# A change to a kernel

A Trainium2 kernel in raw Bass. Each change is traced through the code before it is run; then its result is given, and at the end why.

## The inputs

From the reference program:

~~~python
kernel_name = 'mk_adj_preln_d2_adj_256_f80b5d'
_drawn_inputs = setup_inputs
def setup_inputs(seed: int = 0):
    np.random.seed(seed)
    _w = jnp.asarray
    def _rec_inputs():
        import jax
        import jax.numpy as jnp
        _gk = jax.random.key(seed)
        x = -0.0005146 + 1 * jax.random.normal(jax.random.fold_in(_gk, 1), (8, 2048, 256), jnp.float32)
        _a = jax.random.bernoulli(jax.random.fold_in(_gk, 2), 0.0078125, (8, 2048, 2048))
        adj = _a.astype(jnp.int32)
        return x, adj
    x, adj = _rec_inputs()
    def _L0_gnn_setup():
        import jax, jax.numpy as jnp
        import numpy as np
        B, N, C, OUT, S = (4, 2048, 256, 256, 25)
        DENSITY = 0.008
        key = jax.random.key(seed)
        kA, kX, kW = jax.random.split(key, 3)
        A = jax.random.bernoulli(kA, DENSITY, (B, N, N)).astype(jnp.int32)
        X = jax.random.normal(kX, (B, N, C), dtype=jnp.float32)
        W = jax.random.normal(kW, (2 * C, OUT), dtype=jnp.float32) * np.float32(1.0 / np.sqrt(2 * C))
        b = jnp.zeros((OUT,), dtype=jnp.float32)
        return {'A': A, 'X': X, 'W': W, 'b': b}
    _L0_gnn_all = _L0_gnn_setup()
    _L0_gnn_in = {k: v for k, v in _L0_gnn_all.items() if k in ('W', 'b', )}
    del _L0_gnn_all
    def _L1_gnn_setup():
        import jax, jax.numpy as jnp
        import numpy as np
        B, N, D = (8, 1024, 256)
        H, HO = (4, 64)
        T = 5
        NEG = -1000000000.0
        EPS = 1e-06
        key = jax.random.key(seed)
        ks = jax.random.split(key, 6)
        nodes_embed = jax.random.normal(ks[0], (B, N, D), dtype=jnp.float32)
        node_adj = jax.random.randint(ks[1], (B, N, N), 0, T + 1)
        W = jax.random.normal(ks[2], (H, D, HO), dtype=jnp.float32) * (1.0 / np.sqrt(D))
        a_src = jax.random.normal(ks[3], (H, T, HO), dtype=jnp.float32) * 0.1
        a_dst = jax.random.normal(ks[4], (H, T, HO), dtype=jnp.float32) * 0.1
        bias = jnp.zeros((H, HO), dtype=jnp.float32)
        ln_gamma = jnp.ones((H, HO), dtype=jnp.float32)
        ln_beta = jnp.zeros((H, HO), dtype=jnp.float32)
        return {'nodes_embed': nodes_embed, 'node_adj': node_adj, 'W': W, 'a_src': a_src, 'a_dst': a_dst, 'bias': bias, 'ln_gamma': ln_gamma, 'ln_beta': ln_beta}
    _L1_gnn_all = _L1_gnn_setup()
    _L1_gnn_in = {k: v for k, v in _L1_gnn_all.items() if k in ('W', 'a_src', 'a_dst', 'bias', 'ln_gamma', 'ln_beta', )}
    del _L1_gnn_all
    return {
        "x": x,
        "adj": adj,
        "L0_gnn_W": _L0_gnn_in["W"],
        "L0_gnn_b": _L0_gnn_in["b"],
        "L1_gnn_W": _L1_gnn_in["W"],
        "L1_gnn_a_src": _L1_gnn_in["a_src"],
        "L1_gnn_a_dst": _L1_gnn_in["a_dst"],
        "L1_gnn_bias": _L1_gnn_in["bias"],
        "L1_gnn_ln_gamma": _L1_gnn_in["ln_gamma"],
        "L1_gnn_ln_beta": _L1_gnn_in["ln_beta"],
    }
def setup_inputs(seed=0):
    import zlib
    import numpy as np
    out = dict(_drawn_inputs(seed))
    spreads = {'L0_gnn_b': (0.0, 0.1),
     'L1_gnn_bias': (0.0, 0.1),
     'L1_gnn_ln_gamma': (1.0, 0.2),
     'L1_gnn_ln_beta': (0.0, 0.1)}
    factors = {'L1_gnn_a_src': 5.538, 'L1_gnn_a_dst': 2.91}
    for name, (base, spread) in spreads.items():
        noise = np.random.default_rng([zlib.crc32(name.encode()), seed]).standard_normal(out[name].shape)
        drawn = base * np.exp(spread * noise) if base else spread * noise
        out[name] = jnp.asarray(drawn.astype(out[name].dtype))
    for name, factor in factors.items():
        out[name] = (out[name] * factor).astype(out[name].dtype)
    return out
~~~

## The kernel

This version passes the check below. Parts that the changes do not touch are left out, as marked.

~~~python
from contextlib import ExitStack
import numpy as np
import concourse.bass as bass
from concourse import mybir
ALU = mybir.AluOpType
ACT = mybir.ActivationFunctionType
AX_X = mybir.AxisListType.X
F32 = mybir.dt.float32
BF16 = mybir.dt.bfloat16
I32 = mybir.dt.int32
U32 = mybir.dt.uint32
P = 128
B, N, C = 8, 2048, 256
S = 25
H, E = 4, 64
T = 5
NT = N // P
# ... lines 18 to 27 left out
V = 2 * E + 2
# ... lines 29 to 32 left out
NQ = NT // Q
NB = B * NT
UNITS = B * NQ * H
D, DR = 7, 4
AHEAD, BEHIND = 3, 2
FACTORS, VALUES, EDGES = NT + 2, NT + 3, NT + 4
VOFF = 5
STEPS = range(-1, UNITS + EDGES + 2)
class Chain:
# ... lines 42 to 50 left out
    def ready(self):
        free(self.eng, self.sem, self.last)
# ... lines 53 to 55 left out
def free(eng, sem, n):
    if n > 0:
        eng.wait_ge(sem, n)
def over(ap, axis, shape):
    return ap.unsqueeze(axis).to_broadcast(shape)
def graph_layers(nc, x, adj, w0, b0, w1, a_src, a_dst, bias1, gamma1, beta1, c_ident, c_bits, c_base, c_bit, c_ofs, out):
    with ExitStack() as ctx:
# ... lines 63 to 80 left out
        table = scratch("table", (B * ROWS, C))
        maskT_d = scratch("maskT_d", (B, NT, P, NT, P), BF16)
        x1_d = scratch("x1_d", (B, NT, P, C))
        hp_d = scratch("hp_d", (B, NT, P, H * (E + 1)))
        src_d = scratch("src_d", (B, H, N))
        table_g = table.rearrange("(b r) c -> b r c", b=B)
# ... lines 87 to 147 left out
        eBB = sb("eBB", [P, NT, H, 2])
# ... lines 149 to 151 left out
        vf = [flat[:, i * H * V:(i + 1) * H * V].rearrange("p (a v) -> p a v", v=V) for i in range(3)]
# ... lines 153 to 162 left out
        zero_b = hq[0:B].rearrange("p t h v -> p (t h v)")[:, 0:C]
        hpl = [sb(f"hpl{i}", [P, H, E + 1]) for i in range(4)]
# ... lines 165 to 201 left out
        dT_ps, dd_ok, db_ps, exp_in, exp_ok = sem("dT_ps"), sem("dd_ok"), sem("db_ps"), sem("exp_in"), sem("exp_ok")
        hpl_in = [sem(f"hpl_in{i}") for i in range(4)]
        whole_ok, first_ok, rest_ok, second_ok, val_ok = (sem("whole_ok"), sem("first_ok"), sem("rest_ok"),
                                                          sem("second_ok"), sem("val_ok"))
# ... lines 206 to 222 left out
        def tile_at(k):
            return k if 0 <= k < NB else None
        def unit_at(u):
            return u if 0 <= u < UNITS else None
        def batch_at(j, offset):
            b, rest = divmod(j - offset, NT)
            return b if rest == 0 and 0 <= b < B else None
        def value_at(j, s, offset):
            b, t = divmod((j - VALUES) * NT + s - VOFF - offset, NT * NT)
            return b * NT + t if t < NT and 0 <= b < B else None
        def table_quarter(j, s, offset):
            g = j * NT + s - offset
            if g < 0:
                c, rest = divmod(g + NT, NT // NQ)
            else:
                c, rest = divmod(g, NT // 2)
                c += NQ
            return c if rest == 0 and 0 <= c < B * NQ else None
# ... lines 241 to 267 left out
        def whole_run(block):
            @block.sync
            def _(sp):
# ... lines 271 to 287 left out
                def load_adj(k, hf):
                    free(sp, mask_ok, 2 * k + hf - 1)
                    sp.dma_start(adj_h[hf][:], adj[k // NT, k % NT * P:(k % NT + 1) * P, hf * (N // 2):(hf + 1) * (N // 2)])\
                      .then_inc(adj_in[hf], 16)
                def load_hx(k):
                    b, r = divmod(k, NT)
                    if r == 0:
                        wait_table(sp, b)
                    free(sp, x1_out[k % 4], k // 4 * 16)
                    free(sp, h1_ok, k - 3)
# ... lines 298 to 305 left out
                def store_projected(k):
                    b, r = divmod(k, NT)
# ... lines 308 to 310 left out
                def load_values(n):
                    b, t = divmod(n, NT)
# ... lines 313 to 315 left out
                    free(sp, whole_ok, n - 3)
                    sp.dma_start(hpl[n % 4][:].rearrange("p h v -> p (h v)"), hp_d[b, t]).then_inc(hpl_in[n % 4], 16)
                def load_mask(q, t):
                    k = q * Q + t
                    sp.wait_ge(mT_out[k % 2], (k // 2 + 1) * 16)
                    free(sp, gt_used, (q - 1) * H * NT)
                    sp.dma_start(maskq[q % 2][:, t], maskT_d[k // NT, k % NT]).then_inc(maskq_in[q % 2], 16)
                def load_src(u):
                    b, q, h = u // (NQ * H), u // H % NQ, u % H
                    if u % (NQ * H) == 0:
                        for stored in e_out:
                            sp.wait_ge(stored, (b + 1) * NT // 2 * 16)
                    free(sp, relu_ok, (u - 1) * NT)
                    sp.dma_start(srcb[h % 2][:], src_d[b, h, q * Q * P:(q + 1) * Q * P].partition_broadcast(P))\
                      .then_inc(srcb_in[h % 2], 16)
                def load_x1(q):
                    b, r = divmod(q, NQ)
                    if q == 0:
                        wait_table(sp, B - 1)
                    if r == 0:
                        for stored in x1_out:
                            sp.wait_ge(stored, (b + 1) * NT // 4 * 16)
                    free(sp, out_st[q % 2], q // 2 * 16)
                    sp.dma_start(outq[q % 2][:], x1_d[b, r * Q:(r + 1) * Q].rearrange("t p c -> p t c")).then_inc(xq_in, 16)
                def load_projected(q):
                    b, r = divmod(q, NQ)
                    if q == 0:
                        sp.wait_ge(zero_out, 16)
                    free(sp, hq_used, q * H)
                    sp.dma_start(hq[:].rearrange("p t h v -> p t (h v)"),
                                 hp_d[b, r * Q:(r + 1) * Q].rearrange("t p c -> p t c")).then_inc(hq_in, 16)
                def store_out(q):
                    b, r = divmod(q, NQ)
                    sp.wait_ge(unit_done, (q + 1) * H)
                    sp.dma_start(out[b, r * Q * P:(r + 1) * Q * P, :].rearrange("(t p) c -> p t c", p=P), outq[q % 2][:])\
                      .then_inc(out_st[q % 2], 16)
                def rows_of(ap, c):
                    g, q = divmod(c, NQ)
                    return ap[g, q * Q * P:(q + 1) * Q * P, :].rearrange("(t p) c -> p t c", p=P)
                def load_x0(c):
                    free(sp, x0_out[c % 2], c // 2 * 16)
                    sp.dma_start(x0[c % 2][:], rows_of(x, c)).then_inc(x0_in[c % 2], 16)
                def store_table(c):
                    sp.wait_ge(x0_relu, (c + 1) * Q)
                    sp.dma_start(rows_of(table_g, c), x0[c % 2][:]).then_inc(x0_out[c % 2], 16)
                for j in STEPS:
                    i = j + 1
                    for s in range(NT):
                        c = table_quarter(j, s, 8)
                        if c is not None:
                            store_table(c)
                        c = table_quarter(j, s, 0)
                        if c is not None:
                            load_x0(c)
                        if j == -1 and s == 0:
                            load_small()
                            for hf in range(2):
                                load_adj(0, hf)
                        if j == -1 and s == 5:
                            load_weights()
                            sp.wait_ge(const_ok, 2)
                            sp.dma_start(table_g[:, N, :], zero_b).then_inc(zero_out, 16)
                        if s == 0 and tile_at(i - 4) is not None:
                            store_projected(i - 4)
                        if value_at(j, s, -3) is not None:
                            load_values(value_at(j, s, -3))
                        q, r = divmod(j - (EDGES - Q), H)
                        if s in (4, 10) and r < 2 and 0 <= q < B * NQ:
                            load_mask(q, 2 * r + s // 10)
                        if s == 1 and unit_at(j - EDGES + 1) is not None:
                            load_src(j - EDGES + 1)
                        u = unit_at(j - EDGES)
                        if s == 2 and u is not None and u % H == 0:
                            load_x1(u // H)
                        if s in (4, 8) and tile_at(i + 1) is not None:
                            load_adj(i + 1, s // 8)
                        v = unit_at(j - EDGES - 2)
                        if s == 6 and v is not None and v % H == H - 1:
                            store_out(v // H)
                        if s == 7 and tile_at(i - 3) is not None:
                            store_x1(i - 3)
                        if s == 9 and u is not None and u % H == 0:
                            load_projected(u // H)
                        if s == 11 and tile_at(i) is not None:
                            store_mask(i)
                        if s == 12 and tile_at(i - 1) is not None:
                            load_hx(i - 1)
                for stored in out_st:
# ... lines 404 to 409 stand in the diff
                    if k % NT == 0:
                        wait_table(pool, b)
                    pool.wait_ge(idx_ok, k + 1)
                    for g in range(NR):
                        free(pool, red_ok, 2 * ((k - 1) * NR + g + 1) if k else 0)
                        for i, s in enumerate(GROUPS[g]):
                            pool.indirect_dma_start(
# ... lines 417 to 422 stand in the diff
                link = Chain(dve, dve_c, fresh=True).link
                top, rows, norm, quarter = (Chain(dve, dve_c) for _ in range(4))
                def first_neighbours(k, piece):
                    top.ready()
                    if piece == 0:
                        dve.wait_ge(keys_ok, k + 1)
                        top.done(v.scalar_tensor_tensor(key[:], kps[:, 0:NG], 0.0, base[:], ALU.is_gt, ALU.mult))
                    elif piece == 1:
                        v.tensor_tensor(key[:], key[:], kps[:, 0:NG], ALU.add).then_inc(bytes_ok, 1)
                        dve.wait_ge(bytes_ok, k + 1)
                    elif piece < 9:
                        r, replace = divmod(piece - 2, 2)
                        eight = k32[:, 8 * r:8 * r + 8]
                        if replace:
                            top.done(v.match_replace(out=key[:], in_to_replace=eight, in_values=key[:], imm_value=0.0))
                        else:
                            top.done(v.max(eight, key[:]))
                    elif piece == 9:
                        top.done(v.tensor_copy(ki[:], k32[:, 0:S]))
                    elif piece == 10:
                        v.tensor_scalar(b8[:], ki[:], 8, 3, ALU.logical_shift_right, ALU.logical_shift_left)
                        top.done(v.tensor_tensor(an[:], over(ki[:], 2, [P, S, GB]), over(bitc[:], 1, [P, S, GB]),
                                                 ALU.bitwise_and))
                    elif piece == 11:
                        top.done(v.tensor_tensor(cand[:].rearrange("p (s g) -> p s g", s=S), over(b8[:], 2, [P, S, GB]),
                                                 over(ofsc[:], 1, [P, S, GB]), ALU.subtract))
                    elif piece == 12:
                        top.done(v.scalar_tensor_tensor(cand[:], an[:].rearrange("p s g -> p (s g)"), 0.0,
                                                        cand[:], ALU.is_gt, ALU.mult))
                    elif piece < 20:
                        r, replace = divmod(piece - 13, 2)
                        eight = c32[:, 8 * r:8 * r + 8]
                        if replace:
                            top.done(v.match_replace(out=cand[:], in_to_replace=eight, in_values=cand[:], imm_value=0.0))
                        else:
                            top.done(v.max(eight, cand[:]))
                    else:
                        v.tensor_scalar(idx[k % 2][:], c32[:, 0:S], -1.0, float(k // NT * ROWS + N), ALU.mult, ALU.add)\
                         .then_inc(idx_ok, 1)
                        if k == 0:
                            top.done(v.tensor_copy(degmin[:], c32[:, 0:1]))
                        else:
                            top.done(v.tensor_tensor(degmin[:], degmin[:], c32[:, 0:1], ALU.min))
                def take_max(k, g, half):
                    if half == 0:
                        for s in GROUPS[g]:
                            dve.wait_ge(g_in[s], (k + 1) * 16)
                    c = slice(half * P, (half + 1) * P)
                    v.tensor_reduce(part[:, g, c], gath[g][:, :, c].rearrange("p s c -> p c s"), AX_X, ALU.max)\
                     .then_inc(red_ok, 1)
                def whole_max(k):
                    dve.wait_ge(red_ok, (k + 1) * 2 * NR)
                    v.tensor_tensor(agg[:], part[:, 0, :], part[:, 1, :], ALU.max).then_inc(agg_ok, 1)
                def residual_norm(k, piece):
                    if piece == 0:
                        dve.wait_ge(lin_ok, k + 1)
                        wait_hx(dve, k)
                        v.scalar_tensor_tensor(x1[k % 4], kps[:, NG:2 * NG], 0.0, hx[k % 4][:, 1, :],
                                               ALU.max, ALU.add).then_inc(x1_ok, 1)
                    elif piece == 1:
                        dve.wait_ge(x1_ok, k + 1)
                        norm.done(v.bn_stats(st1[:], x1[k % 4]))
                    elif piece == 2:
                        norm.ready()
                        v.bn_aggr(mv1[:], st1[:]).then_inc(var1_ok, 1)
                    elif piece == 3:
                        dve.wait_ge(root1_ok, k + 1)
                        norm.done(v.reciprocal(rs1[:, 0:1], rs1[:, 0:1]))
                    else:
                        norm.ready()
                        v.scalar_tensor_tensor(rs1[:, 1:2], mv1[:, 0:1], -1.0, rs1[:, 0:1], ALU.mult, ALU.mult)\
                         .then_inc(ln1_ok, 1)
                def norm_quarter(c, piece):
                    r = rs0[c % 2]
                    quarter.ready()
                    if piece == 0:
                        dve.wait_ge(x0_in[c % 2], (c // 2 + 1) * 16)
                        for t in range(Q):
                            ins = v.bn_stats(st0[:, t, :], x0[c % 2][:, t, :])
                        quarter.done(ins)
                    elif piece == 1:
                        free(dve, x0_norm, c)
                        for t in range(Q):
                            ins = v.bn_aggr(mv0[:, t, :], st0[:, t, :])
                        quarter.done(ins)
                    elif piece == 2:
                        v.tensor_copy(r[:], mv0[:, :, 1]).then_inc(x0_var, 1)
                    elif piece == 3:
                        dve.wait_ge(x0_root, c + 1)
                        quarter.done(v.reciprocal(r[:], r[:]))
                    else:
                        v.scalar_tensor_tensor(nm0[c % 2][:], mv0[:, :, 0], -1.0, r[:], ALU.mult, ALU.mult)\
                         .then_inc(x0_norm, 1)
                def factors(b, piece):
                    e = b % 2
                    s2, d2 = sd2[:, :, 0:H], sd2[:, :, H:2 * H]
                    if piece == 0:
                        dve.wait_ge(hp_ok, 3 * (b + 1) * NT)
                        link(v.tensor_copy(sd2[:], sd[:]))
                        dve.sem_inc(sd_ok, 1)
                        v.tensor_scalar(kd[e][:], d2, BIG, None, ALU.mult)
                        link(v.tensor_scalar(negd[:], d2, -1.0, None, ALU.mult))
                        v.tensor_reduce(dmm[:, 0:H], d2.rearrange("p t h -> p h t"), AX_X, ALU.max)
                        v.tensor_reduce(dmm[:, H:2 * H], negd[:].rearrange("p t h -> p h t"), AX_X, ALU.max).then_inc(dd_ok, 1)
                    elif piece == 1:
                        dve.wait_ge(dT_ps, b + 1)
                        link(v.tensor_reduce(drow[:], cps[0:2 * H, 0:P], AX_X, ALU.max))
                        v.tensor_scalar(ddiag[:], ident[0:2 * H, 0:2 * H], drow[:, 0:1], None, ALU.mult).then_inc(dd_ok, 1)
                    elif piece == 2:
                        dve.wait_ge(db_ps, b + 1)
                        link(v.tensor_copy(dmax[:], cps[:, P:P + 2 * H]))
                        dmx = over(dmax[:, 0:H], 1, [P, NT, H])
                        free(dve, exp_ok, 4 * b)
                        v.tensor_tensor(tmpz[:], d2, dmx, ALU.subtract).then_inc(exp_in, 1)
                        link(v.tensor_tensor(tmpn[:], s2, dmx, ALU.add))
                        link(v.tensor_scalar(tmpp[:], tmpn[:], 0.0, None, ALU.max))
                        v.tensor_scalar(tmpn[:], tmpn[:], 0.0, None, ALU.min).then_inc(exp_in, 1)
                    else:
                        link(v.tensor_reduce(gtmp[:, 0:1], dmax[:], AX_X, ALU.max))
                        link(v.tensor_scalar(gtmp[:, 0:1], gtmp[:, 0:1], 1.0e18, None, ALU.is_le))
                        link(v.tensor_tensor(good[:, 0:1], good[:, 0:1], gtmp[:, 0:1], ALU.min))
                        link(v.tensor_tensor(gtmp[:], dmax[:, 0:H], dmax[:, H:2 * H], ALU.add))
                        link(v.tensor_scalar(gtmp[:], gtmp[:], RANGE, None, ALU.is_le))
                        link(v.tensor_reduce(gtmp[:, 0:1], gtmp[:], AX_X, ALU.min))
                        link(v.tensor_tensor(good[:, 2:3], good[:, 2:3], gtmp[:, 0:1], ALU.min))
# ... lines 548 to 560 stand in the diff
                        dve.wait_ge(second_ok, n + 1)
                        v.tensor_tensor(o[:, :, 2, :], vt, o[:, :, 1, :], ALU.subtract).then_inc(val_ok, 1)
                def unit_edges(n):
                    u, jt = divmod(n, NT)
                    q = u // H
                    if jt == 0:
                        dve.wait_ge(maskq_in[q % 2], (q // 2 + 1) * 16 * Q)
                    dve.wait_ge(relu_ok, n + 1)
                    free(dve, gt_used, n + 1 - D)
                    v.tensor_tensor(gt[n % D][:].rearrange("p (t r) -> p t r", t=Q),
                                    rb[n % DR][:].rearrange("p (t r) -> p t r", t=Q),
                                    maskq[q % 2][:, :, jt, :], ALU.min).then_inc(gt_ok, 1)
                def each(ap, n=E):
                    return over(ap, 2, [P, Q, n])
                def halves(ap):
                    return ap.rearrange("p (b h) v -> p b h v", h=2)
                def unit_rows(u, piece):
                    b, q, h = u // (NQ * H), u // H, u % H
                    t4 = slice(q % NQ * Q, (q % NQ + 1) * Q)
                    tail = u >= UNITS - NQ * H
                    rows.ready()
                    gs = sums[u % 2]
                    if piece == 0:
                        dve.wait_ge(gt_used, (u + 1) * NT)
                        rows.done(v.tensor_tensor(halves(graw[:]), gs[:, :, :, 0:E + 1], halves(each(eA[b % 2][:, t4, h], E + 1)),
                                                  ALU.mult))
                    elif piece == 1:
                        dve.wait_ge(mraw_ok, u + 1)
                        v.tensor_tensor(halves(f0[:]), halves(mraw[u % 2][:]), gs[:, :, :, E + 1:V], ALU.subtract).then_inc(acc_used, 1)
                    elif piece == 2:
                        dve.wait_ge(acc_used, u + 1)
                        rows.done(v.tensor_tensor(f0[:], f0[:], each(eA1[b % 2][:, t4, h], E + 1), ALU.mult))
                    elif piece == 3:
                        rows.done(v.tensor_tensor(f0[:], f0[:], graw[:], ALU.add))
                    elif piece == 4:
                        rows.done(v.tensor_scalar(rden[:], f0[:, :, E], 1.0e-37, None, ALU.max))
                    elif piece == 5:
                        rows.done(v.reciprocal(rden[:], rden[:]))
                    elif piece == 6:
                        rows.done(v.tensor_tensor(f1[:], f0[:, :, 0:E], each(rden[:]), ALU.mult))
                    elif piece == 7:
                        rows.done(v.tensor_tensor(f1[:], f1[:], over(bias_b[:, h, :], 1, [P, Q, E]), ALU.add))
                    elif piece == 8:
                        dve.wait_ge(hq_in, (q + 1) * 16)
                        v.scalar_tensor_tensor(f1[:], f1[:], 0.0, hq[:, :, h, 0:E], ALU.max, ALU.add)\
                         .then_inc(hq_used, 1)
                    elif piece == 9:
                        if tail:
                            dve.wait_ge(hq_used, u + 1)
                            link(v.tensor_reduce(msum[:], f1[:], AX_X, ALU.add))
                        else:
                            dve.wait_ge(msum_ok, (u + 1) * Q)
                        v.tensor_scalar(negm[:], msum[:], -1.0 / E, None, ALU.mult).then_inc(negm_ok, 1)
                    elif piece == 10:
                        dve.wait_ge(root2_ok, u + 1)
                        rows.done(v.reciprocal(var[:], var[:]))
                    elif piece == 11:
                        v.tensor_tensor(nm2[:], negm[:], var[:], ALU.mult).then_inc(nm2_ok, 1)
                    elif piece == 12:
                        if tail:
                            dve.wait_ge(nm2_ok, u + 1)
                            link(v.tensor_tensor(f1[:], f1[:], each(var[:]), ALU.mult))
                            link(v.tensor_tensor(f1[:], f1[:], each(nm2[:]), ALU.add))
                        else:
                            dve.wait_ge(app_ok, (u + 1) * Q)
                        rows.done(v.tensor_tensor(f1[:], f1[:], over(gamma_b[:, h, :], 1, [P, Q, E]), ALU.mult))
                    elif piece == 13:
                        rows.done(v.tensor_tensor(f1[:], f1[:], over(beta_b[:, h, :], 1, [P, Q, E]), ALU.add))
                    else:
                        dve.wait_ge(xq_in, (q + 1) * 16)
                        o = outq[q % 2][:, :, h * E:(h + 1) * E]
                        v.tensor_tensor(o, f1[:], o, ALU.add).then_inc(unit_done, 1)
                TOP = {s: (2 * s, 2 * s + 1) for s in range(0, 10)} | {10: (20, None)}
                ROWS_AT = {4: (0, 1), 5: (2, 3), 6: (4, 5), 7: (6, 7), 8: (8, None), 12: (9, None)}
                LATE = {0: 10, 1: 11, 4: 12, 5: 13, 6: 14}
                NORM = {7: (0,), 8: (1,), 9: (2,), 11: (3,), 12: (4,)}
                MAXES = {5: (0, 0), 6: (0, 1), 13: (1, 0), 14: (1, 1)}
                def preamble():
                    v.memset(ones[:], 1.0).then_inc(const_ok, 1)
                    v.memset(zero_b, 0.0).then_inc(const_ok, 1)
                    v.memset(minus1[:], -1.0)
                    v.memset(odd[:], 0.0)
                    v.memset(good[:], 1.0)
                    for i in range(2):
                        v.memset(hps[i][:, :, E:E + 1], 1.0)
                    v.memset(epsc[:, 0:1], EPS0)
                    v.memset(epsc[:, 1:2], EPS1).then_inc(const_ok, 1)
                    dve.wait_ge(const_in, 16 * 5)
                    v.tensor_copy(identb[:], ident[:]).then_inc(const_ok, 1)
                def attention_weights():
                    dve.wait_ge(weight_in, 16 * 9)
                    for k in range(2):
                        w = r1[:, k, 0:C].rearrange("p (h e) -> p h e", h=H)
                        for j, a in enumerate((asrc, adst)):
                            link(v.tensor_tensor(wa_tmp, w, a, ALU.mult))
                            link(v.tensor_reduce(r1[:, k, C + H * j:C + H * j + H], wa_tmp, AX_X, ALU.add))
                    dve.sem_inc(r1_ok, 1)
                def whole_checks(b):
                    if b == B - 1:
                        top.ready()
                        link(v.tensor_scalar(degmin[:], degmin[:], 0.0, None, ALU.is_gt))
                        link(v.tensor_tensor(good[:, 1:2], good[:, 1:2], degmin[:], ALU.min))
                    dve.wait_ge(mT_ok, 2 * (b + 1) * NT)
                    link(v.tensor_reduce(gtmp[:, 0:2], chk[b % 2][:], AX_X, ALU.add))
                    link(v.tensor_scalar(gtmp[:, 0:1], gtmp[:, 0:1], -float(NT * N), None, ALU.add))
                    link(v.scalar_tensor_tensor(gtmp[:, 0:1], gtmp[:, 1:2], -8.0, gtmp[:, 0:1], ALU.mult, ALU.add))
                    link(v.tensor_tensor(odd[:], odd[:], gtmp[:, 0:1], ALU.add))
                preamble()
                for j in STEPS:
                    i = j + 1
                    for s in range(NT):
                        for piece in range(5):
                            c = table_quarter(j, s, 2 + piece)
                            if c is not None:
                                norm_quarter(c, piece)
                        if j == 1 and s == 8:
                            attention_weights()
                        ta, tb = TOP.get(s, (None, None))
                        ra, rb_ = ROWS_AT.get(s, (None, None))
                        u0, u1, u2 = (unit_at(j - EDGES - d) for d in range(3))
                        if u0 is not None:
                            unit_edges(u0 * NT + s)
                        if tile_at(i - 1) is not None and ta is not None:
                            first_neighbours(i - 1, ta)
                        if u1 is not None and ra is not None:
                            unit_rows(u1, ra)
                        if u2 is not None and s in LATE:
                            unit_rows(u2, LATE[s])
                        for piece in NORM.get(s, ()):
                            if tile_at(i - 3) is not None:
                                residual_norm(i - 3, piece)
                        if tile_at(i - 1) is not None and tb is not None:
                            first_neighbours(i - 1, tb)
                        if u1 is not None and rb_ is not None:
                            unit_rows(u1, rb_)
                        if tile_at(i - 2) is not None and s in MAXES:
                            take_max(i - 2, *MAXES[s])
                        if tile_at(i - 2) is not None and s == 15:
                            whole_max(i - 2)
# ... lines 700 to 706 stand in the diff
                        whole_checks(i // NT - 1)
            @block.tensor
            def _(pe):
                mm, turn = nc.tensor.matmul, nc.tensor.transpose
                def turn_activations(k):
                    pe.wait_ge(agg_ok, k + 1)
                    wait_hx(pe, k)
                    free(pe, hp_ok, 3 * k)
                    for i in range(2):
                        turn(cps[:, i * P:(i + 1) * P], hx[k % 4][:, 0, i * P:(i + 1) * P], ident[:])
                    for i in range(2):
                        ins = turn(cps[:, (2 + i) * P:(3 + i) * P], agg[:, i * P:(i + 1) * P], ident[:])
                    ins.then_inc(hT_ps, 1)
                def turn_mask(k, hf):
                    m = 2 * k + hf
                    pe.wait_ge(mask_ok, m + 1)
                    free(pe, mT_ok, m)
                    for i in range(NT // 2):
                        ins = turn(tps[:, i * P:(i + 1) * P], mask_h[hf][:, i * P:(i + 1) * P], identb[:])
                    ins.then_inc(turn_ok, 1)
                def dense0(k):
                    pe.wait_ge(hT_ok, k + 1)
                    free(pe, x1_ok, k)
                    free(pe, bytes_ok, min(k + 3, NB))
                    o = kps[:, NG:2 * NG]
                    for i in range(4):
                        mm(o, hT[:, i, :], w0_sb[:, i, :], start=(i == 0), stop=False)
                    mm(o, ones[0:1, :], b0_sb[:], start=False, stop=True).then_inc(lin_ok, 1)
                def group_bytes(k):
                    pe.wait_ge(mT_ok, 2 * k + 2)
                    free(pe, x1_ok, k - 2)
                    free(pe, bytes_ok, k)
                    for t in range(NT):
                        ins = mm(kps[:, t * GPT:(t + 1) * GPT], mT[k % 2][:, t, :], bits_w[:], start=True, stop=True)
                    ins.then_inc(keys_ok, 1)
                def turn_h1(k):
                    pe.wait_ge(h1_ok, k + 1)
                    b = batch_at(k + 2, FACTORS)
                    if b is not None:
                        pe.wait_ge(exp_in, 2 * b + 1)
                    for i in range(2):
                        ins = turn(cps[:, i * P:(i + 1) * P], h1[:, i * P:(i + 1) * P], ident[:])
                    ins.then_inc(h1T_ps, 1)
                def project1(k):
                    pe.wait_ge(h1T_ok, k + 1)
                    if k == 0:
                        pe.wait_ge(r1_ok, 1)
                    for i in range(2):
                        mm(cps[:, 0:W1N], h1T[:, i, :], r1[:, i, :], start=(i == 0), stop=(i == 1))
                    for i in range(2):
                        ins = mm(cps[0:H, 3 * P:4 * P], r1[:, i, C:C + H], h1T[:, i, :], start=(i == 0), stop=(i == 1))
                    ins.then_inc(hp_ps, 1)
                def factors(b, piece):
                    if piece == 0:
                        pe.wait_ge(dd_ok, 2 * b + 1)
                        free(pe, hT_ok, min((b + 1) * NT + 1, NB))
                        turn(cps[0:2 * H, 0:P], dmm[:], ident[:]).then_inc(dT_ps, 1)
                    else:
                        pe.wait_ge(dd_ok, 2 * b + 2)
                        mm(cps[:, P:P + 2 * H], ones[0:2 * H, :], ddiag[:], start=True, stop=True).then_inc(db_ps, 1)
                def unit_edges(n):
                    u, jt = divmod(n, NT)
                    h = u % H
                    pe.wait_ge(gt_ok, n + 1)
                    if jt == 0:
                        free(pe, acc_used, u - 1)
                    for t in range(Q):
                        o = acc[u % 2][:, t // 2, t % 2 * V:(t % 2 + 1) * V]
                        for part in range(K3):
                            ins = mm(o, gt[n % D][:, t * P:(t + 1) * P], val[:, jt * H + h, part, :],
                                     start=(jt == 0 and part == 0 and t % 2 == 0), stop=(jt == NT - 1 and part == K3 - 1),
                                     skip_group_check=True)
                    ins.then_inc(gt_used, 1)
                def unit_masked(u, t):
                    q, h, w = u // H, u % H, E + 1
                    if t == 0:
                        pe.wait_ge(maskq_in[q % 2], (q // 2 + 1) * 16 * Q)
                        if u % (NQ * H) == 0:
                            pe.wait_ge(val_ok, u + NT)
                        free(pe, mraw_ok, u)
# ... lines 787 to 824 left out
            def _(act):
# ... lines 826 to 829 left out
                def make_mask(k, hf):
                    m = 2 * k + hf
                    act.wait_ge(adj_in[hf], (k + 1) * 16)
                    free(act, turn_ok, m - 1)
                    a.activation(mask_h[hf][:], adj_h[hf][:], ACT.Square, bias=minus1[:, 0:1], scale=4.0,
                                 accum_out=chk[k // NT % 2][:, 0, m % (2 * NT):m % (2 * NT) + 1]).then_inc(mask_ok, 1)
                def mask_out(k, hf):
                    m = 2 * k + hf
                    act.wait_ge(turn_ok, m + 1)
                    if hf == 0:
                        free(act, mT_out[k % 2], k // 2 * 16)
# ... lines 841 to 852 left out
                def projected_out(k):
                    act.wait_ge(hp_ps, k + 1)
                    free(act, hp_out[k % 2], k // 2 * 16)
                    free(act, e_out[k % 2], k // 2 * 16)
                    free(act, sd_ok, k // NT)
# ... lines 858 to 868 left out
                def factors(b, piece):
                    act.wait_ge(exp_in, 2 * b + piece + 1)
                    if piece == 0:
                        free(act, whole_ok, b * NT)
                        a.activation(eBB[:, :, :, 0], tmpz[:], ACT.Exp).then_inc(exp_ok, 1)
                        a.activation(eBB[:, :, :, 1], tmpz[:], ACT.Exp, scale=SLOPE).then_inc(exp_ok, 1)
                    else:
                        a.activation(eA[b % 2][:], tmpn[:], ACT.Exp, scale=1.0 - SLOPE).then_inc(exp_ok, 1)
                        a.activation(eA1[b % 2][:], tmpp[:], ACT.Exp, scale=SLOPE - 1.0).then_inc(exp_ok, 1)
                def values(n, part_of):
                    t = n % NT
                    act.wait_ge(rest_ok if part_of else whole_ok, n + 1)
# ... lines 881 to 883 left out
                    a.copy(val[:, t * H:(t + 1) * H, part_of, :], vf[n % 3]).then_inc(second_ok if part_of else first_ok, 1)
                def masked_out(u):
                    act.wait_ge(macc_ok, u + 1)
                    free(act, acc_used, u - 1)
                    a.copy(mraw[u % 2][:].rearrange("p t v -> p (t v)"), macc[:, 0:Q * (E + 1)]).then_inc(mraw_ok, 1)
                def unit_signs(n):
                    u, jt = divmod(n, NT)
# ... lines 891 to 893 left out
                    free(act, gt_ok, n + 1 - DR)
# ... lines 895 to 912 left out
                for j in STEPS:
                    i = j + 1
                    for s in range(NT):
# ... lines 916 to 918 left out
                        for offset, piece in ((4, table_root), (7, table_rows)):
                            c = table_quarter(j, s, offset)
# ... lines 921 to 952 left out
        def direct_attention():
# ... lines 954 to 971 left out
            with nc.Fori(0, B) as b:
                with nc.Block() as block:
# ... lines 974 to 984 left out
                    def _(dve):
                        link = Chain(dve, dve_c, fresh=True).link
                        dve.wait_ge(gen_in, 48)
                        for t in range(NT):
                            for i in range(2):
                                hv = hpg[:, t, :, 0:E]
                                for y in range(T):
                                    ins = nc.vector.tensor_tensor(prod[:, :, y, :], hv, a_all[i][:, :, y, :], ALU.mult)
# ... lines 993 to 1008 left out
                with nc.Fori(0, NT) as k:
                    with nc.Block() as block:
                        @block.sync
                        def _(sp):
# ... lines 1013 to 1016 left out
                            for n in range(H * T):
                                free(sp, dst_used, n - 1)
# ... lines 1019 to 1023 left out
                        def _(dve):
# ... lines 1025 to 1027 left out
                            for h in range(H):
                                free(dve, pT_ps, 4 * h)
                                for t in range(T):
# ... lines 1031 to 1034 left out
                                    link(v.scalar_tensor_tensor(term[:] if t else wgt[:], adjg[:], float(t + 1), term[:],
                                                                ALU.is_equal, ALU.mult))
                                    if t:
                                        link(v.tensor_tensor(wgt[:], wgt[:], term[:], ALU.add))
                                link(v.scalar_tensor_tensor(wgt[:], wgt[:], SLOPE, wgt[:], ALU.mult, ALU.max))
                                link(v.tensor_scalar(term[:], adjg[:], 0.0, NEG, ALU.is_equal, ALU.mult))
                                link(v.tensor_tensor(wgt[:], wgt[:], term[:], ALU.add))
                                link(v.tensor_reduce(mx[:], wgt[:], AX_X, ALU.max))
                                v.tensor_scalar(mx[:], mx[:], -1.0, None, ALU.mult).then_inc(w_ok, 1)
# ... lines 1044 to 1046 left out
                                link(v.tensor_scalar(one[:], ops[:, 0:E], den[:, 0:1], None, ALU.mult))
# ... lines 1048 to 1054 left out
                                link(v.tensor_scalar(one[:], one[:], mv[:, 0:1], root[:, 0:1], ALU.subtract, ALU.mult))
                                link(v.tensor_tensor(one[:], one[:], gamma_b[:, h, :], ALU.mult))
# ... lines 1057 to 1061 left out
                        def _(act):
                            for h in range(H):
# ... lines 1064 to 1066 left out
                                for g in range(4):
                                    act.wait_ge(pT_ps, 4 * h + g + 1)
                                    free(act, o_ps, h)
# ... lines 1070 to 1073 left out
                        def _(pe):
                            for h in range(H):
                                pe.wait_ge(p_ok, h + 1)
                                for g in range(4):
                                    free(pe, pT_ok, 4 * (h - 1) + g + 1)
# ... lines 1079 to 1125 left out
def kernel(**inputs):
# ... lines 1127 to 1134 left out
    args.append(nc.dram_tensor("out", (B, N, C), F32, kind="ExternalOutput").ap())
# ... lines 1136 to 1138 left out
~~~

## The check

Each version is built for the chip and then run in the instruction-level simulator with its race detector on. The run must end, and the outputs must be finite and agree with the reference within bounds. A version can fail by a data race, a semaphore race, a deadlock, NaN or inf, wrong values, a read of memory that it has not written, or a refusal by the build. The simulator fills memory that was never written with NaN and refuses most reads of bytes that still belong to an earlier tile.

## Change 1, to the kernel above

~~~diff
--- before.py
+++ after.py
@@ -404,6 +404,16 @@
                     sp.wait_ge(stored, B * NQ // 2 * 16)
             @block.gpsimd
             def _(pool):
+                def whole_values(n):
+                    b, t = divmod(n, NT)
+                    vt = vf[n % 3]
+                    pool.wait_ge(hpl_in[n % 4], (n // 4 + 1) * 16)
+                    pool.wait_ge(exp_ok, 4 * (b + 1))
+                    free(pool, val_ok, n - 2)
+                    nc.gpsimd.tensor_tensor(vt.rearrange("p h (i e) -> p h i e", i=2), over(hpl[n % 4][:], 2, [P, H, 2, E + 1]),
+                                            over(eBB[:, t], 3, [P, H, 2, E + 1]), ALU.mult).then_inc(whole_ok, 1)
+                WHOLE_AT = {(0, s): n for n, s in enumerate((6, 8, 10, 13, 15, 17, 19, 21, 23))}
+                WHOLE_AT.update({(1, s): 9 + s for s in range(7)})
                 pool.wait_ge(zero_out, 16)
                 for k in range(NB):
                     b = k // NT
@@ -417,6 +427,11 @@
                                 out=gath[g][:, i, :], out_offset=None, in_=table[0:(b + 1) * ROWS],
                                 in_offset=bass.IndirectOffsetOnAxis(ap=idx[k % 2][:, s:s + 1], axis=0),
                             ).then_inc(g_in[s], 16)
+                            vb, rest = divmod(k - VALUES + 1, NT)
+                            if (rest, s) in WHOLE_AT and 0 <= vb < B:
+                                whole_values(vb * NT + WHOLE_AT[rest, s])
+                for n in range((B - 1) * NT, NB):
+                    whole_values(n)
             @block.vector
             def _(dve):
                 v = nc.vector
@@ -548,13 +563,7 @@
                 def values(n, piece):
                     t = n % NT
                     vt, o = vf[n % 3], val[:, t * H:(t + 1) * H]
-                    if piece == 0:
-                        dve.wait_ge(hpl_in[n % 4], (n // 4 + 1) * 16)
-                        free(dve, val_ok, n - 2)
-                        dve.wait_ge(exp_ok, 4 * (n // NT + 1))
-                        v.tensor_tensor(vt.rearrange("p h (i e) -> p h i e", i=2), over(hpl[n % 4][:], 2, [P, H, 2, E + 1]),
-                                        over(eBB[:, t], 3, [P, H, 2, E + 1]), ALU.mult).then_inc(whole_ok, 1)
-                    elif piece == 1:
+                    if piece == 1:
                         dve.wait_ge(first_ok, n + 1)
                         v.tensor_tensor(vt, vt, o[:, :, 0, :], ALU.subtract).then_inc(rest_ok, 1)
                     else:
@@ -700,7 +709,7 @@
                         b = batch_at(j, FACTORS)
                         if b is not None and s in (3, 6, 8, 9):
                             factors(b, (3, 6, 8, 9).index(s))
-                        for piece, offset in ((2, 2), (1, 1), (0, -1)):
+                        for piece, offset in ((2, 2), (1, 1)):
                             if value_at(j, s, offset) is not None:
                                 values(value_at(j, s, offset), piece)
                     if i % NT == 0 and NT <= i <= NB:
~~~

### Trace

1. Hunks in order.
 - Hunk 1: the Pool stream gains `whole_values(n)`. It writes `vf[n % 3]`, reads `hpl[n % 4]` and `eBB`, waits on `hpl_in`, `exp_ok` and `val_ok`, and increments `whole_ok`. `WHOLE_AT` is a placement table.
 - Hunk 2: after a gather, a value tile is issued where the table says; a tail loop covers batch `B - 1`.
 - Hunk 3: piece 0 of `values` leaves the Vector engine, with its three waits.
 - Hunk 4: its call at offset -1 goes.

2. Coverage. With NT = 16 and VALUES = 19, `divmod(k - VALUES + 1, NT)` is `divmod(k - 18, 16)`.
 - k = 0..17 gives vb = -2 or -1, excluded.
 - k = 18 gives (0, 0): nine entries, n = 0..8, after gathers s = 6, 8, 10, 13, 15, 17, 19, 21, 23.
 - k = 19 gives (0, 1): s = 0..6, n = 9..15.
 - Middle: k = 66, 67 serve batch 3. Last: k = 114, 115 serve batch 6.
 - Batch 7 would need k = 130, beyond 127; the tail issues n = 112..127.
 Each of 128 tiles is issued once, in ascending order if `GROUPS` lists s in ascending order. The line defining `GROUPS` is left out; two groups (`part[:, 0]`, `part[:, 1]`) cover 25 neighbours.

3. Operand legality. The new instruction multiplies `hpl`, allocated by `sb`, with `eBB`, also `sb`, into a slice of `flat`. The line for `flat` is left out, but DMA-independent use of `vf` by a copy does not place it; the printed names of PSUM tiles in `whole_run` are `kps`, `cps`, `tps`, `acc`, `macc`. The Trainium skill's GPSIMD page bars that engine from PSUM only, and lists elementwise two-input work as legal though slower. Shapes [P, 4, 2, 65] are those of the removed instruction, since V = 130. Each core handles its own 16 partitions and every operand starts at partition 0, so no cross-core read arises.

4. Does the buffer rotation still hold? `free(pool, val_ok, n - 2)` for n = 3 waits for 1, that is, the end of value tile 0. Its last access to `vf[0]` is the piece-2 subtraction that carries `val_ok`. The ScalarE copies of tile 0 precede that through `second_ok`. For n = 15 it waits for 13, covering tile 12. Closed for writes after reads.

5. Does the Vector engine read `vt` before Pool finishes? Piece 1 waits `first_ok >= n + 1`. ScalarE's first copy waits `whole_ok >= n + 1` (the printed `act.wait_ge(rest_ok if part_of else whole_ok, n + 1)`), which Pool increments on completion. The removed waits on `hpl_in` and `exp_ok` guarded only piece 0's own reads; `tmpz` keeps `free(dve, exp_ok, 4 * b)`. Ordered through ScalarE.

6. Inputs. `load_values(n)` waits `whole_ok >= n - 3` before refilling `hpl[n % 4]`, so tile n - 4 has been read. The matching `hpl_in` wait is (n // 4 + 1) * 16, one load in flight per semaphore. ScalarE overwrites `eBB` for batch b only after `whole_ok >= 16 * b`. Pool reads after `exp_ok >= 4 * (b + 1)`. `whole_ok` now has one incrementing engine, Pool only, and the waits are monotone. No semaphore ambiguity.

7. Can Pool and the Vector engine wait on each other? Gathers of tile 18 now sit behind value tiles that need `val_ok`, and `val_ok` comes from the Vector queue, which waits for those gathers in `take_max`. At step j it runs `take_max(j - 1)`, so tile 18 is at j = 19: group 0 at s = 5, 6, group 1 at s = 13, 14. Piece 2 of tile t is at s = 7 + t, and piece 1 at 6 + t.
 - Group 0: if it ends at s = 12, only n = 0, 1, 2 sit among its gathers. They need no `val_ok`, only `exp_ok >= 4` and the loads at SP slots 2, 3, 4 of j = 19. The exponent inputs are issued at j = 18, s = 8. So s = 5 can pass.
 - Group 1: n = 3..8 sit after gathers 13..23. The last, n = 8, needs `val_ok >= 6`, tile 5, whose piece 2 is at s = 12, one slot before the group-1 wait at s = 13. This holds with no slack.
 - The piece-1 call at s = 12 is tile 6, needing n = 6, needing `val_ok >= 4`, done at s = 10.

8. Tile 19. Its gathers need `idx_ok >= 20`, given by piece 20 at j = 19, s = 10, and `red_ok` of tile 18. n = 9 needs `val_ok >= 7`, tile 6 at s = 13, after `take_max` of tile 18, which does not depend on n = 9. n = 15 needs 13, tile 12 at 7 + 12 = 19, i.e. j = 20, s = 3, before group 0 of tile 19 is awaited at j = 20, s = 5. No cycle here.

9. SP queue. `load_values(n)` is at slot 2 + n. n = 10 at s = 12 needs `whole_ok >= 7`, tile 6, whose `val_ok >= 4` comes at s = 10. n = 15 at j = 20, s = 1 needs 12, tile 11, after gather 2 of tile 19 with `val_ok >= 9`, from s = 15 of j = 19. The loads those tiles use were issued earlier (n = 11 at s = 13). SP does not wait on its own later work.

10. Later batches. At j = 35 the same slots recur with k = 34, 35, now beside the units. Those units wait on PE and ScalarE work for older tiles; `agg_ok` of tile 34 arrives only after s = 15. ScalarE's placement of `values` is left out. Its consumers sit at offsets 1 and 2, and its printed waits do not name gathers of the current tile. Factors of batch 7 need `whole_ok >= 112`, met at k = 115, and the tail tiles then follow `exp_ok >= 32`, with no gathers behind them.

11. Is `GROUPS` a threat? A first group reaching s = 13 and beyond with a gather after it would place n = 3 before the s = 5 wait and jam. The jump from 10 to 13 in the table fits a 13/12 split, but the line is unseen and supplies no fault.

12. Weighing: races are closed by `val_ok`, `whole_ok` and `first_ok`, and the arithmetic is unchanged. The riskiest point is the Pool wait for `val_ok >= 6` inside tile 18's second group; it is closed by piece 2 of tile 5 standing at s = 12, ahead of `MAXES` slot 13. The forecast is a pass, with deadlock as the remaining risk.

Verdict before the run: it passes the check (chance of passing: 83 in 100).

### Result

The version passed the check. It also gave the right result on a Trainium2 chip.

## Why change 1 passed

A near version deadlocked:

~~~text
DeadlockException: Deadlock detected!
simulate(): machine quiescent with 7 timeline(s) still parked — deadlock:
  Core 0: PL waits for DVE, DVE waits for PL.
  The program has branches, so an instruction said to be still to come may never run.
  Core 0: PL is stuck at I-4698 (TensorTensor, kernel.py:413): val_ok (Sem189) is 0 and must be >= 1. DVE I-16125 (TensorTensor, kernel.py:569) would add 1, but comes 12 instructions after I-16106, where DVE is stuck; 127 more instructions would add to it.
[cut]
~~~

From that version to this one:

~~~diff
--- before.py
+++ after.py
@@ -413,4 +413,6 @@
                     nc.gpsimd.tensor_tensor(vt.rearrange("p h (i e) -> p h i e", i=2), over(hpl[n % 4][:], 2, [P, H, 2, E + 1]),
                                             over(eBB[:, t], 3, [P, H, 2, E + 1]), ALU.mult).then_inc(whole_ok, 1)
+                WHOLE_AT = {(0, s): n for n, s in enumerate((6, 8, 10, 13, 15, 17, 19, 21, 23))}
+                WHOLE_AT.update({(1, s): 9 + s for s in range(7)})
                 pool.wait_ge(zero_out, 16)
                 for k in range(NB):
@@ -427,6 +429,6 @@
                             ).then_inc(g_in[s], 16)
                             vb, rest = divmod(k - VALUES + 1, NT)
-                            if rest == 0 and 0 <= vb < B and s % 3 != 2 and s < 24:
-                                whole_values(vb * NT + s // 3 * 2 + s % 3)
+                            if (rest, s) in WHOLE_AT and 0 <= vb < B:
+                                whole_values(vb * NT + WHOLE_AT[rest, s])
                 for n in range((B - 1) * NT, NB):
                     whole_values(n)
~~~

The version holds because of where each value tile sits among the gathers. On Pool, `free(pool, val_ok, n - 2)` holds every later gather behind it. `val_ok` comes from the Vector queue, which waits for those gathers in `take_max`. At j = 19 tile 18's maxima stand at s = 5, 6 and 13, 14; piece 2 of value tile t stands at s = 7 + t.

The near version issued n = 3 after gather 4 (`s // 3 * 2 + s % 3` gives 2 + 1). It needs `val_ok` >= 1, which is tile 0 at s = 7, behind the `take_max` at s = 5 that needs gather 5. The message agrees: "val_ok (Sem189) is 0 and must be >= 1", with "PL waits for DVE, DVE waits for PL". The Vector wait is not named; it is likely `g_in[5]`.

`WHOLE_AT` puts only n = 0, 1, 2 at gathers 6, 8, 10, and these need no `val_ok`. n = 3 moves to gather 13, and n = 8, after gather 23, needs tile 5 at s = 12, one slot before the second group is awaited. n = 9 to 15 move to the next tile. The rule, that a queue's wait must not precede work its signaller awaits before the awaited increment, comes from the code and the message.

The trace in hindsight. The forecast was right. Step 7 decided it: it found the loop between Pool's `val_ok` wait and `take_max`, and showed n = 8 needs tile 5 at s = 12 before slot 13. Step 8 does the same for n = 9 and n = 15, the latter needing tile 12 at j = 20, s = 3. Step 5 is false in one clause: the removed `exp_ok` wait did not guard only piece 0's own reads, because `unit_rows` on the Vector engine reads `eA` and `eA1` with no `exp_ok` wait of its own. Those reads stay ordered, since Pool now waits for `exp_ok >= 4 * (b + 1)` and `whole_ok`, ScalarE's first copy and `first_ok` carry that order to piece 1, so the step's conclusion holds.

Steps 2, 7 and 11 rested on the left-out `GROUPS` line; the pass removes the doubt of a jam. Step 3 could not place `flat`; the pass on the chip settles that Pool may write it. Step 10 leaned on ScalarE placement lines that are left out, and the pass closes the deadlock doubt there.

To carry over. When work with a back-pressure wait is moved onto a queue that also issues gathers, check for each item that the awaited increment stands, on its own queue, before the first wait for any gather issued behind that item.
